# Reworked staging and sending of gated token rows on GpSimd: four row slots, one step per choice, and a new schedule for the last three quads

A Trainium2 kernel in raw Bass, reviewed for correctness before it was run.

## The reference

~~~python
import numpy as np
import jax
import jax.numpy as jnp
def _softmax(x, axis=-1):
    return jax.nn.softmax(x, axis=axis)
def _gelu(x):
    return jax.nn.gelu(x, approximate=True)
def _silu(x):
    return jax.nn.silu(x)
def _sigmoid(x):
    return jax.nn.sigmoid(x)
def _layernorm(x, axis=-1, eps=1e-05):
    m = jnp.mean(x, axis=axis, keepdims=True)
    v = jnp.var(x, axis=axis, keepdims=True)
    return (x - m) / jnp.sqrt(v + eps)
def _scatter_add(tgt, idx, src, axis=0):
    return tgt.at[idx].add(src)
def _segment_sum(src, seg, n):
    return jax.ops.segment_sum(src, seg, n)
kernel_name = 'mk_xattn_ffn_d1_seqx_r8_b61e9e'
def setup_inputs(seed: int=0):
    np.random.seed(seed)
    _w = jnp.asarray
    def _rec_inputs():
        import jax
        import jax.numpy as jnp
        _rk = jax.random.key(seed)
        x = -0.0002928 + 1 * jax.random.normal(jax.random.fold_in(_rk, 1), (64, 128, 128), jnp.float32)
        _lenS = 128 - jax.random.randint(jax.random.fold_in(_rk, 7), (64,), 0, max(1, 128 // 4) + 1, jnp.int32)
        _lenS2 = 120 - jax.random.randint(jax.random.fold_in(_rk, 8), (64,), 0, max(1, 120 // 4) + 1, jnp.int32)
        _ctx_1024P = jax.random.normal(jax.random.fold_in(_rk, 11), (64, 16, 128), jnp.float32)
        _ctx_1024c = jax.random.dirichlet(jax.random.fold_in(_rk, 511), 0.3 * jnp.ones((16,), jnp.float32), (64, 120))
        _ctx_1024t = jnp.einsum('bsk,bkd->bsd', _ctx_1024c, _ctx_1024P)
        _ctx_1024t = _ctx_1024t * jax.lax.rsqrt(jnp.mean(jnp.square(_ctx_1024t)) + 1e-12) * 0.953939
        ctx_1024 = -1.39393e-06 + 0.999914 * (_ctx_1024t + 0.3 * jax.random.normal(jax.random.fold_in(_rk, 611), (64, 120, 128), jnp.float32))
        return (x, ctx_1024)
    x, ctx_1024 = _rec_inputs()
    def _L0_xattn_setup():
        import jax, jax.numpy as jnp
        import numpy as np
        D_MODEL = 128
        HEAD = 16
        D_K = D_MODEL // HEAD
        key = jax.random.key(seed)
        ks = jax.random.split(key, 11)
        B, S = (2, 256)
        scale = 1.0 / np.sqrt(D_MODEL)
        inp = {'q': jax.random.normal(ks[0], (B, S, D_MODEL), dtype=jnp.float32), 'k': jax.random.normal(ks[1], (B, S, D_MODEL), dtype=jnp.float32), 'v': jax.random.normal(ks[2], (B, S, D_MODEL), dtype=jnp.float32), 'wq': jax.random.normal(ks[3], (D_MODEL, D_MODEL), dtype=jnp.float32) * scale, 'bq': jnp.zeros((D_MODEL,), dtype=jnp.float32), 'wk': jax.random.normal(ks[4], (D_MODEL, D_MODEL), dtype=jnp.float32) * scale, 'bk': jnp.zeros((D_MODEL,), dtype=jnp.float32), 'wv': jax.random.normal(ks[5], (D_MODEL, D_MODEL), dtype=jnp.float32) * scale, 'bv': jnp.zeros((D_MODEL,), dtype=jnp.float32), 'wo': jax.random.normal(ks[6], (D_MODEL, D_MODEL), dtype=jnp.float32) * scale, 'bo': jnp.zeros((D_MODEL,), dtype=jnp.float32)}
        return inp
    _L0_xattn_all = _L0_xattn_setup()
    _L0_xattn_in = {k: v for k, v in _L0_xattn_all.items() if k in ('wq', 'bq', 'wk', 'bk', 'wv', 'bv', 'wo', 'bo')}
    del _L0_xattn_all
    def _L0_ffn_setup():
        import jax, jax.numpy as jnp
        import numpy as np
        TOP_K = 2
        NUM_EXPERTS = 8
        DIM = 128
        HIDDEN = 352
        BS, SLEN = (2, 128)
        def _grouped_ffn(x, w1, w2, w3, counts):
            num_experts = w1.shape[0]
            ends = jnp.cumsum(counts)
            starts = ends - counts
            t = jnp.arange(x.shape[0])
            out = jnp.zeros((x.shape[0], w2.shape[-1]), x.dtype)
            for e in range(num_experts):
                m = ((t >= starts[e]) & (t < ends[e])).astype(x.dtype)[:, None]
                xe = x * m
                h = jax.nn.silu(xe @ w1[e]) * (xe @ w3[e])
                out = out + h @ w2[e] * m
            return out
        key = jax.random.key(seed)
        k = jax.random.split(key, 5)
        std = 0.02
        return {'x': jax.random.normal(k[0], (BS, SLEN, DIM), jnp.float32), 'gate_w': jax.random.normal(k[1], (NUM_EXPERTS, DIM), jnp.float32) * std, 'expert_bias': jnp.zeros((NUM_EXPERTS,), jnp.float32), 'w1': jax.random.normal(k[2], (NUM_EXPERTS, DIM, HIDDEN), jnp.float32) * std, 'w2': jax.random.normal(k[3], (NUM_EXPERTS, HIDDEN, DIM), jnp.float32) * std, 'w3': jax.random.normal(k[4], (NUM_EXPERTS, DIM, HIDDEN), jnp.float32) * std}
    _L0_ffn_all = _L0_ffn_setup()
    _L0_ffn_in = {k: v for k, v in _L0_ffn_all.items() if k in ('gate_w', 'expert_bias', 'w1', 'w2', 'w3')}
    del _L0_ffn_all
    return {'x': x, 'ctx_1024': ctx_1024, 'L0_xattn_wq': _L0_xattn_in['wq'], 'L0_xattn_bq': _L0_xattn_in['bq'], 'L0_xattn_wk': _L0_xattn_in['wk'], 'L0_xattn_bk': _L0_xattn_in['bk'], 'L0_xattn_wv': _L0_xattn_in['wv'], 'L0_xattn_bv': _L0_xattn_in['bv'], 'L0_xattn_wo': _L0_xattn_in['wo'], 'L0_xattn_bo': _L0_xattn_in['bo'], 'L0_ffn_gate_w': _L0_ffn_in['gate_w'], 'L0_ffn_expert_bias': _L0_ffn_in['expert_bias'], 'L0_ffn_w1': _L0_ffn_in['w1'], 'L0_ffn_w2': _L0_ffn_in['w2'], 'L0_ffn_w3': _L0_ffn_in['w3']}
def reference(x, ctx_1024, L0_xattn_wq, L0_xattn_bq, L0_xattn_wk, L0_xattn_bk, L0_xattn_wv, L0_xattn_bv, L0_xattn_wo, L0_xattn_bo, L0_ffn_gate_w, L0_ffn_expert_bias, L0_ffn_w1, L0_ffn_w2, L0_ffn_w3):
    import jax
    import jax.numpy as jnp
    def _L0_xattn_ref(q, k, v, wq, bq, wk, bk, wv, bv, wo, bo):
        import jax, jax.numpy as jnp
        import numpy as np
        D_MODEL = 128
        HEAD = 16
        D_K = D_MODEL // HEAD
        B, S, _ = q.shape
        def proj(x, w, b):
            y = x @ w.T + b
            return y.reshape(B, -1, HEAD, D_K).transpose(0, 2, 1, 3)
        qh, kh, vh = (proj(q, wq, bq), proj(k, wk, bk), proj(v, wv, bv))
        scores = jnp.einsum('bhqd,bhkd->bhqk', qh, kh) / jnp.sqrt(jnp.float32(D_K))
        probs = jax.nn.softmax(scores, axis=-1)
        ctx = jnp.einsum('bhqk,bhkd->bhqd', probs, vh)
        concat = ctx.transpose(0, 2, 1, 3).reshape(B, S, D_MODEL)
        return concat @ wo.T + bo
    def _L0_ffn_ref(x, gate_w, expert_bias, w1, w2, w3):
        import jax, jax.numpy as jnp
        import numpy as np
        TOP_K = 2
        NUM_EXPERTS = 8
        DIM = 128
        HIDDEN = 352
        BS, SLEN = (2, 128)
        def _grouped_ffn(x, w1, w2, w3, counts):
            num_experts = w1.shape[0]
            ends = jnp.cumsum(counts)
            starts = ends - counts
            t = jnp.arange(x.shape[0])
            out = jnp.zeros((x.shape[0], w2.shape[-1]), x.dtype)
            for e in range(num_experts):
                m = ((t >= starts[e]) & (t < ends[e])).astype(x.dtype)[:, None]
                xe = x * m
                h = jax.nn.silu(xe @ w1[e]) * (xe @ w3[e])
                out = out + h @ w2[e] * m
            return out
        bs, slen, dim = x.shape
        num_experts = gate_w.shape[0]
        xf = x.reshape(bs * slen, dim)
        scores = jax.nn.softmax((xf @ gate_w.T).astype(jnp.float32), axis=-1)
        _, sel = jax.lax.top_k(scores + expert_bias, TOP_K)
        top_scores = jnp.take_along_axis(scores, sel, axis=1).reshape(-1)
        sel_flat = sel.reshape(-1)
        counts = jnp.zeros((num_experts,), jnp.int32).at[sel_flat].add(1)
        order = jnp.argsort(sel_flat, stable=True)
        top_scores_sorted = top_scores[order]
        token_idx = order // TOP_K
        routed = xf[token_idx] * top_scores_sorted[:, None].astype(xf.dtype)
        routed_out = _grouped_ffn(routed, w1, w2, w3, counts)
        out = jnp.zeros_like(xf).at[token_idx].add(routed_out)
        return out.reshape(bs, slen, dim)
    x = x + _L0_xattn_ref(_layernorm(x, axis=-1), ctx_1024, ctx_1024, L0_xattn_wq, L0_xattn_bq, L0_xattn_wk, L0_xattn_bk, L0_xattn_wv, L0_xattn_bv, L0_xattn_wo, L0_xattn_bo)
    x = x + _L0_ffn_ref(_layernorm(x, axis=-1), L0_ffn_gate_w, L0_ffn_expert_bias, L0_ffn_w1, L0_ffn_w2, L0_ffn_w3)
    return x
_drawn_inputs = setup_inputs
def setup_inputs(seed=0):
    import zlib
    import numpy as np
    out = dict(_drawn_inputs(seed))
    spreads = {'L0_xattn_bq': (0.0, 0.374),
     'L0_xattn_bk': (0.0, 0.8),
     'L0_xattn_bv': (0.0, 0.1),
     'L0_xattn_bo': (0.0, 0.1),
     'L0_ffn_expert_bias': (0.0, 0.8)}
    factors = {'L0_ffn_gate_w': 8.0, 'L0_ffn_w1': 8.0, 'L0_ffn_w2': 8.0, 'L0_ffn_w3': 8.0}
    for name, (base, spread) in spreads.items():
        noise = np.random.default_rng([zlib.crc32(name.encode()), seed]).standard_normal(out[name].shape)
        drawn = base * np.exp(spread * noise) if base else spread * noise
        out[name] = jnp.asarray(drawn.astype(out[name].dtype))
    for name, factor in factors.items():
        out[name] = (out[name] * factor).astype(out[name].dtype)
    return out
~~~

## The kernel before

This version passed the check below.

Parts that the change does not touch are left out, as marked.

~~~python
from collections import namedtuple
from contextlib import ExitStack
import concourse.bass as bass
from concourse import mybir
F32 = mybir.dt.float32
F32R = mybir.dt.float32r
BF16 = mybir.dt.bfloat16
I32 = mybir.dt.int32
U32 = mybir.dt.uint32
ALU = mybir.AluOpType
ACT = mybir.ActivationFunctionType
AX = mybir.AxisListType
P = 128
HEADS = 16
EPS = 1e-5
def due(n):
    return not isinstance(n, int) or n > 0
def at(step, i, count, first=0):
    if first <= i < count:
        step(i)
def build(nc, x, ctx_in, wqT, bq, wkT, bk, wvT, bv, woT, bo, gateT, ebias, w1, w2, w3, out):
    B, S, D = x.shape
    K = ctx_in.shape[1]
    DH = D // HEADS
    E, _, HID = w1.shape
    T = B * S
    SCALE = float(DH) ** -0.5
    QUADS, PAIRS, HALVES = B // 4, B // 2, 2 * B
    HC = (HID + P - 1) // P
    CHUNK = [min(P, HID - c * P) for c in range(HC)]
    EARLY = QUADS * 3 // 4
    PART = EARLY, QUADS - EARLY
    T_OF = [4 * S * n for n in PART]
    CAP = [n + P for n in T_OF]
    NT_OF = [2 * n // P + E - 1 for n in T_OF]
    NT, NT0 = sum(NT_OF), NT_OF[0]
    assert NT0 <= P
    SPARE = (E - 1) * P
    ROW = D + 1
    NOWHERE = 4 * T
    VW = 32
    B_Q = HEADS
    assert S == P and D == P and HEADS == 16 and DH == 8 and B % 4 == 0
    xs_dram = [nc.dram_tensor(f"expert_rows{i}", [E * n + SPARE, ROW], F32, kind="Internal").ap()
               for i, n in enumerate(CAP)]
    qk_dram = nc.dram_tensor("head_rows", [2, P, 4 * P + 4 * K], F32, kind="Internal").ap()
    nm_dram = nc.dram_tensor("maxima", [2, 2 * B_Q * P], F32, kind="Internal").ap()
    y_dram = [nc.dram_tensor(f"expert_results{i}", [2 * n, D], F32, kind="Internal").ap()
              for i, n in enumerate(T_OF)]
    table_dram = nc.dram_tensor("tile_table", [2, 2, P], I32, kind="Internal").ap()
    with ExitStack() as stack:
        def sb(name, shape, dt=F32):
            return stack.enter_context(nc.sbuf_tensor(name, shape, dt))
        def ps(name, shape, dt=F32):
            return stack.enter_context(nc.psum_tensor(name, shape, dt))
        names = iter(range(10 ** 6))
        def sem(name):
            return stack.enter_context(nc.semaphore(name))
# ... lines 59 to 70 left out
        minus_half = sb("minus_half", [P, 1])
        place_of = sb("place_of", [P, B, 2], I32)
        padding = sb("padding", [P, ROW])
        x_s, c_s = sb("x_s", [P, 3, 2 * D]), sb("c_s", [P, 3, 2 * D])
        x2 = sb("x2", [P, B, D])
# ... lines 76 to 82 left out
        QH, QL, KH, KL = slice(0, 2 * P), slice(2 * P, 4 * P), slice(4 * P, 4 * P + 2 * K), slice(4 * P + 2 * K, 4 * P + 4 * K)
        qs, ks = sb("qs", [P, 3, 4, 2, 2, P], F32R), sb("ks", [P, 3, 4, 2 * K], F32R)
        v1 = sb("v1", [P, 8 * HEADS * VW])
        nm, nm_s = sb("nm", [P, 2, 2 * HEADS]), sb("nm_s", [2 * HEADS, 2, P], F32R)
        pT = sb("pT", [P, 2048])
        uT = sb("uT", [P, 4 * P])
        rden, on, onT = sb("rden", [P, 16, 2]), sb("on", [P, 2, D]), sb("onT", [P, 2 * P])
        xn2, xn2T = sb("xn2", [P, 2, 4, D]), sb("xn2T", [P, 4 * P])
        lmax, ex, esum, rsum = sb("lmax", [P, 4]), sb("ex", [P, 4, E]), sb("esum", [P, 4]), sb("rsum", [P, 4])
        prb, biased = sb("prb", [P, 4, E]), sb("biased", [P, 4, E])
        top, topi = sb("top", [P, 4, 8]), sb("topi", [P, 4, 8], U32)
        chosen = sb("chosen", [P, 2, 5, 2, E], BF16)
        gate_w, gates = sb("gate_w", [P, 4, 2, E]), sb("gates", [P, 2, 4, 2])
        row_of = sb("row_of", [P, 2, 5, E])
        place_w, places = sb("place_w", [P, 4, 2, E]), sb("places", [P, 2, 4, 2], I32)
        rows = sb("rows", [P, 2, 2, ROW])
        second_row = sb("second_row", [P, E]); big = sb("big", [P, 4000])
        region_less = sb("region_less", [P, 2, E])
        upto_e = sb("upto_e", [P, E, E])
        cnt, ntile, jump = sb("cnt", [P, E], I32), sb("ntile", [P, E], I32), sb("jump", [P, E])
        part, upto = sb("part", [P, E, E]), sb("upto", [P, E])
        tvec, passed, skip = sb("tvec", [P, 1]), sb("passed", [P, 1]), sb("skip", [P, 1])
        passes, skips = sb("passes", [P, E]), sb("skips", [P, E])
        tile_col = sb("tile_col", [P, 2, 2], I32)
        ends = sb("ends", [1, 2, E], I32)
        t_exp, t_row = sb("t_exp", [1, 8 + (NT + 3) // 4 * 4], I32), sb("t_row", [1, NT], I32)
        NX = 12
        old_q = qs[:, :, :, :, :, :].rearrange("p r s e b q -> p r (s e b q)").bitcast(F32)
        xs = old_q[:, 2, 0:NX * ROW].rearrange("p (q r) -> p q r", q=NX)
        xsT_h, xsT_l = (qk[:, n, 0:4 * P].rearrange("p (q t) -> p q t", q=4) for n in range(2))
        free = 0
# ... lines 114 to 119 left out
        y_s = v1[:, free:free + 4 * D].rearrange("p (q d) -> p q d", q=4)
        LG, YB = 4, 4
        both = old_q[:, 0:2, :].rearrange("p r n -> p (r n)").rearrange("p (y g k d) -> p y g k d", y=YB, g=LG, k=2)
        score_b, turned_b = ps("score_b", [P, 2, 512]), ps("turned_b", [P, 2, 512])
        u_b, m_a, m_b, m_c = (ps(n, [P, 512]) for n in ("u_b", "m_a", "m_b", "m_c"))
        h1_b, h3_b = (score_b[:, 0, :], score_b[:, 1, :]), (turned_b[:, 0, :], turned_b[:, 1, :])
        hT_b, y_b = m_a, u_b
        def xT_b(t):
            return score_b[:, 1, t * P:t * P + P] if t < 2 else turned_b[:, 1, 0:P] if t == 2 else m_c[:, 0:P]
        weights, ffn_weights, consts = sem("weights"), sem("ffn_weights"), sem("consts")
        late_weights, cleared_q, cleared_v = sem("late_weights"), sem("cleared_q"), sem("cleared_v")
        ready, bo_p, bo_ready = (sem(n) for n in ("ready", "bo_p", "bo_ready"))
        spare_r, linked = sem("spare_r"), sem("linked")
        weights_h, weights_l = sem("weights_h"), sem("weights_l")
        piece_in = [sem(f"piece_in{n}") for n in range(2)]
        ATTENTION = ("stats1 var1 eps1 mean1 rstd1 shift1 xn xbo T T_e qk qh ql kh kl v v_e S max mT nm_e ST exp PV "
                     "U back rden on onT onT_e O x2 stats2 var2 eps2 mean2 rstd2 shift2 xn2 xn2T xn2T_e logits "
                     "lmax lsub ex esum rsum prb biased top topi chosen gate_w gates pos row_of place_w places "
                     "rows placed").split()
        c = namedtuple("Attention", ATTENTION)(*[sem("a_" + n) for n in ATTENTION])
        x_in, c_in = [sem(f"x_in{n}") for n in range(3)], [sem(f"c_in{n}") for n in range(3)]
        qk_out, nm_out, nm_in = sem("qk_out"), sem("nm_out"), sem("nm_in")
        stacked_q, stacked_k = sem("stacked_q"), sem("stacked_k")
        scat = [sem(f"scat{n}") for n in range(2)]
        table, ended, padded, pad_rows = sem("table"), sem("ended"), sem("padded"), sem("pad_rows")
        counted, table_out = sem("counted"), sem("table_out")
        EXPERTS = "xT xT_h xT_l h act hid hT hT_e y y_e".split()
        f = namedtuple("Experts", EXPERTS)(*[sem("f_" + n) for n in EXPERTS])
        tile_in = [sem(f"tile_in{n}") for n in range(NX)]
        tile_out = [sem(f"tile_out{n}") for n in range(4)]
        y_in = [sem(f"y_in{n}") for n in range(YB)]
        added, total, stored = sem("added"), sem("total"), [sem(f"stored{n}") for n in range(YB)]
        block = stack.enter_context(nc.Block())
        N_WEIGHTS, N_LATE, N_CONSTS, N_READY = 7, 5, 18, 3
        PIECES = 2 * E
        STACK_Q, STACK_K = 16 * 6, 16 * 3
        def piece(n):
            e = n // 2
            cols = slice(e * HID, e * HID + HID)
            return (w1, w1_h[:, cols], w1_l[:, cols], e) if n % 2 == 0 else (w3, w3_h[:, cols], w3_l[:, cols], e)
        def tile(step, t):
            if 0 <= t < NT:
                step(t, t % 4)
        def three_passes(eng, out, lhs, rhs, **where):
# ... lines 164 to 166 left out
            return eng.matmul(out, ll, rh, start=False, stop=True, **where)
        def settled(eng):
            eng.nop(nofuse=True)
        @block.sync
        def _(eng):
# ... lines 172 to 228 left out
            for dst, src in ((bo_b, bo), (eb_b, ebias)):
                n = src.shape[0]
                eng.dma_start(dst[:, :], src.rearrange("(a n) -> a n", a=1).broadcast_to((P, n))).then_inc(late_weights, 16)
            def later(n):
                if 2 <= n < 2 + HC:
# ... lines 234 to 237 left out
                if 5 <= n < 5 + E - 1:
                    if n == 5:
                        eng.wait_ge(pad_rows, 2)
                    for i in range(2):
                        r = E * CAP[i] + (n - 5) * P
                        eng.dma_start(xs_dram[i][r:r + P, :], padding[:, :]).then_inc(spare_r, 16)
            for n in range(-6, QUADS + 6):
                at(write_rows, 2 * n + 6, PAIRS)
# ... lines 246 to 266 left out
                    eng.dma_start(xs_dram[i][bass.ds(row, P), :], padding[:, :]).then_inc(padded, 16)
            def write_table(i):
                n, first = NT_OF[i], NT0 * i
                eng.wait_ge(counted, 2 * (i + 1))
                eng.wait_ge(linked, 1)
                for k in range(2):
                    eng.dma_start(table_dram[i, k].rearrange("(p a) -> p a", a=1), tile_col[:, i, k:k + 1]
                                  ).then_inc(table_out, 16)
                eng.wait_ge(table_out, 32 * (i + 1))
                for k, dst in enumerate((t_row[0:1, first:first + n], t_exp[0:1, 4 + first:4 + first + n])):
                    eng.dma_start(dst, table_dram[i, k:k + 1, 0:n]).then_inc(table, 16)
            def tiles_ready(i):
                for h in range(2):
                    eng.wait_ge(scat[h], 16 * 4 * sum(PART[:i + 1]))
                eng.wait_ge(padded, 16 * E * (i + 1))
                eng.wait_ge(spare_r, 16 * 2 * (E - 1))
                eng.wait_ge(table, 32 * (i + 1))
            def tile_load(t, q):
                i = t >= NT0
                if t == 0: eng.wait_ge(c.ST, HALVES - 8)
                if due(t - NX + 1):
                    eng.wait_ge(f.xT, t - NX + 1)
                    eng.wait_ge(tile_out[q], ((t - NX) // 4 + 1) * 16)
                row = eng.value_load(t_row[0:1, t:t + 1], min_val=0, max_val=E * CAP[i] + SPARE - P)
                eng.dma_start(xs[:, t % NX, :], xs_dram[i][bass.ds(row, P), :]).then_inc(tile_in[t % NX], 16)
            def results_there(i):
                for q in range(4):
                    eng.wait_ge(tile_out[q], 16 * ((sum(NT_OF[:i + 1]) - q + 3) // 4))
            def y_load(n):
                q, i = n % YB, n >= EARLY
                if n < YB: eng.wait_ge(c.ST, HALVES)
                if due(n - YB + 1): eng.wait_ge(total, n - YB + 1)
                first = (n - EARLY * i) * LG
                src = y_dram[i].rearrange("(p b k) d -> p b k d", p=P, k=2)[:, first:first + LG, :, :]
                eng.dma_start(both[:, q, :, :, :], src).then_inc(y_in[q], 16)
            pad_ends(0)
            write_table(0)
            tiles_ready(0)
            for t in range(NT):
                if t == NT0 - 30:
                    write_table(1)
# ... lines 308 to 313 left out
                if n == 0:
                    results_there(0)
                if n >= 0 and n % 2 == 0:
                    at(y_load, n // 2, EARLY)
            results_there(1)
# ... lines 319 to 321 left out
        def _(eng):
# ... lines 323 to 341 left out
            const(eng.affine_select(out=upto_e[:, :, :], in_=upto_e[:, :, :], compare_op=ALU.is_ge, fill=0.0,
                                    base=0, pattern=[[1, E], [-1, E]], channel_multiplier=0))
            for i, dst in enumerate((row_of[:, 1, 4, :], second_row[:, :])):
                const(eng.iota(dst, [[CAP[i], E]], base=0, channel_multiplier=0, allow_small_or_imprecise_dtypes=True))
            for i, dst in enumerate((place_of[:, 0:4 * EARLY, :], place_of[:, 4 * EARLY:B, :])):
                const(eng.iota(dst, [[2, 4 * PART[i]], [1, 2]], base=0, channel_multiplier=2 * 4 * PART[i]))
            const(eng.iota(tvec[:, :], [[1, 1]], base=0, channel_multiplier=1,
                           allow_small_or_imprecise_dtypes=True))
# ... lines 350 to 352 left out
            eng.memset(padding[:, 0:D], 0.0).then_inc(pad_rows, 1)
            eng.memset(padding[:, D:ROW].bitcast(I32), NOWHERE).then_inc(pad_rows, 1)
            def clear_values(p):
                part = v1[:, p * 2 * HEADS * VW:(p + 1) * 2 * HEADS * VW]
                eng.memset(part, 0.0).then_inc(cleared_v, 1)
                eng.wait_ge(cleared_v, 2 * p + 1)
                settled(eng)
                eng.memset(part.rearrange("p (n w) -> p n w", w=VW)[:, :, DH:DH + 1], 1.0).then_inc(cleared_v, 1)
            def rstd(m, var, used, eps, mean, rstd_, shift, mv, ve, mn, rs, sh):
                def run(n):
                    h = n % 2
                    eng.wait_ge(var, m * n + m)
                    if due(m * n - m): eng.wait_ge(used, m * n - m)
                    settled(eng)
                    eng.tensor_scalar(ve[:, h, :], mv[:, h, :, 1], EPS, None, ALU.add).then_inc(eps, 1)
                    eng.tensor_scalar(mn[:, h, :], mv[:, h, :, 0], -1.0, None, ALU.mult).then_inc(mean, 1)
                    eng.wait_ge(eps, n + 1)
                    eng.tensor_tensor(rs[:, h, :], ve[:, h, :], minus_half[:, :].broadcast_to((P, m)),
                                      ALU.pow).then_inc(rstd_, 1)
                    eng.wait_ge(rstd_, n + 1)
                    eng.wait_ge(mean, n + 1)
                    settled(eng)
                    eng.tensor_tensor(sh[:, h, :], mn[:, h, :], rs[:, h, :], ALU.mult).then_inc(shift, 1)
                return run
            def keep_input(p):
                if p == 0:
                    eng.wait_ge(bo_ready, 1)
                eng.wait_ge(x_in[p % 3], 16 * (p // 3 + 1))
                settled(eng)
                eng.tensor_tensor(x2[:, 2 * p:2 * p + 2, :], x_s[:, p % 3, :].rearrange("p (b d) -> p b d", b=2),
                                  bo_sum[:, :].unsqueeze(1).broadcast_to((P, 2, D)), ALU.add).then_inc(c.xbo, 1)
            def gated_rows(b):
                n, u, h = b // 4, b % 4, b % 2
                eng.wait_ge(c.gates, n + 1)
                eng.wait_ge(c.xn2, b + 1)
                if due(b - h): eng.wait_ge(scat[h], 16 * (b - h))
                settled(eng)
                eng.tensor_tensor(rows[:, h, :, 0:D], xn2[:, n % 2, u:u + 1, :].broadcast_to((P, 2, D)),
                                  gates[:, n % 2, u, :].unsqueeze(2).broadcast_to((P, 2, D)), ALU.mult).then_inc(c.rows, 1)
                eng.tensor_copy(rows[:, h, :, D:ROW].bitcast(I32),
                                place_of[:, b:b + 1, :].rearrange("p a k -> p k a")).then_inc(c.placed, 1)
            def send(b, k):
                n, u, h = b // 4, b % 4, b % 2
                if k == 0:
                    eng.wait_ge(c.places, n + 1)
                    eng.wait_ge(c.rows, b + 1)
                    eng.wait_ge(c.placed, b + 1)
                    settled(eng)
                eng.indirect_dma_start(
                    xs_dram[n >= EARLY], bass.IndirectOffsetOnAxis(ap=places[:, n % 2, u, k:k + 1], axis=0),
                    rows[:, h, k, :], None).then_inc(scat[h], 16)
            def scatter(b):
                gated_rows(b)
                send(b, 0)
                send(b, 1)
            rstd1 = rstd(2, c.var1, c.xn, c.eps1, c.mean1, c.rstd1, c.shift1, mv1, ve1, mn1, rs1, sh1)
            rstd2 = rstd(4, c.var2, c.xn2, c.eps2, c.mean2, c.rstd2, c.shift2, mv2, ve2, mn2, rs2, sh2)
            for n in range(-6, QUADS - 2):
                at(keep_input, 2 * n + 9, PAIRS)
                at(keep_input, 2 * n + 10, PAIRS)
                at(rstd1, 2 * n + 10, PAIRS)
                at(clear_values, 2 * n + 10, 4)
                at(scatter, 4 * n - 4, B)
                at(scatter, 4 * n - 3, B)
                at(scatter, 4 * n - 2, B)
                at(scatter, 4 * n - 1, B)
                at(rstd2, n + 1, QUADS)
                at(rstd1, 2 * n + 11, PAIRS)
                at(clear_values, 2 * n + 11, 4)
            def results(t, q):
                i = t >= NT0
                eng.wait_ge(f.y_e, t + 1)
                if t < NX: eng.wait_ge(tile_in[t], 16)
                settled(eng)
                where = xs[:, t % NX, D:ROW].bitcast(I32)
                eng.indirect_dma_start(
                    y_dram[i], bass.IndirectOffsetOnAxis(ap=where, axis=0), y_s[:, q, :], None,
                    bounds_check=2 * T_OF[i] - 1, oob_is_err=False).then_inc(tile_out[q], 16)
            def part_of_sending(n):
                b, part = divmod(n, 3)
                if part == 0:
                    gated_rows(b)
                else:
                    send(b, part - 1)
            for r in range(-2, NT + 2):
                tile(results, r - 2)
                if r == 5:
                    rstd2(QUADS - 1)
                for n, first in ((QUADS - 3, -2), (QUADS - 2, 22), (QUADS - 1, 46)):
                    if r in range(first, first + 24, 2):
                        part_of_sending(12 * n + (r - first) // 2)
        @block.vector
        def _(eng):
            def clear_queries(p):
                eng.memset(qs[:, p, :, :, :, :].bitcast(F32), 0.0).then_inc(cleared_q, 1)
            clear_queries(0)
            eng.wait_ge(weights, 16 * N_WEIGHTS)
            for dst, src in ((wq_p, wq_s), (wk_p, wk_s)):
                eng.tensor_scalar(dst[:, :].rearrange("p (h d e) -> p h e d", e=2, d=DH),
                                  src[:, :].rearrange("p (h e d) -> p h e d", e=2, d=DH),
                                  SCALE if src is wq_s else 1.0, None, ALU.mult).then_inc(ready, 1)
            eng.tensor_scalar(bqs_s[:, :], bq_s[:, :], SCALE, None, ALU.mult).then_inc(ready, 1)
            eng.wait_ge(bo_p, 1)
            eng.tensor_tensor(bo_sum[:, :], bo_b[:, :], m_c[:, 0:D], ALU.add).then_inc(bo_ready, 1)
            def stats1(b):
                p, u = b // 2, b % 2
                eng.wait_ge(x_in[p % 3], 16 * (p // 3 + 1))
                if due(b - 3): eng.wait_ge(c.var1, b - 3)
                settled(eng)
                eng.bn_stats(st1[:, b % 4, :], x_s[:, p % 3, u * D:u * D + D]).then_inc(c.stats1, 1)
            def var1(b):
                p, u = b // 2, b % 2
                eng.wait_ge(c.stats1, b + 1)
                if due(p - 1): eng.wait_ge(c.shift1, p - 1)
                settled(eng)
                eng.bn_aggr(mv1[:, p % 2, u, :], st1[:, b % 4, :]).then_inc(c.var1, 1)
            def low_q(p):
# ... lines 470 to 492 left out
            def divide(m):
                eng.wait_ge(c.rden, m + 1)
                if due(m): eng.wait_ge(c.onT, m)
                eng.tensor_tensor(on[:, :, :].rearrange("p b (t j d) -> p (b t) j d", j=2, d=DH),
                                  o_all[:, :, 0:2 * DH + 2].rearrange("p t (j e) -> p t j e", j=2)[:, :, :, 0:DH],
                                  rden[:, :, :].unsqueeze(3).broadcast_to((P, 16, 2, DH)), ALU.mult).then_inc(c.on, 1)
            def residual(m):
                eng.wait_ge(c.O, m + 1)
# ... lines 501 to 503 left out
            def stats2(b):
                eng.wait_ge(c.x2, b // 2 + 1)
                if due(b - 3): eng.wait_ge(c.var2, b - 3)
                settled(eng)
                eng.bn_stats(st2[:, b % 4, :], x2[:, b, :]).then_inc(c.stats2, 1)
            def var2(b):
                n, u = b // 4, b % 4
                eng.wait_ge(c.stats2, b + 1)
                if due(n - 1): eng.wait_ge(c.shift2, n - 1)
                settled(eng)
                eng.bn_aggr(mv2[:, n % 2, u, :], st2[:, u, :]).then_inc(c.var2, 1)
            logit = m_b[:, 0:4 * E].rearrange("p (b e) -> p b e", e=E)
            def over_e(a):
                return a.unsqueeze(2).broadcast_to((P, 4, E))
            def logit_max(n):
                eng.wait_ge(c.logits, n + 1)
# ... lines 520 to 533 left out
            def probabilities(n):
                eng.wait_ge(c.rsum, n + 1)
                if due(n): eng.wait_ge(c.gate_w, n)
                eng.tensor_tensor(prb[:, :, :], ex[:, :, :], over_e(rsum[:, :]), ALU.mult).then_inc(c.prb, 1)
            def bias(n):
                eng.wait_ge(c.prb, n + 1)
                if due(n): eng.wait_ge(c.topi, 4 * n)
                eng.tensor_tensor(biased[:, :, :], prb[:, :, :], eb_b[:, :].unsqueeze(1).broadcast_to((P, 4, E)),
                                  ALU.add).then_inc(c.biased, 1)
            def best(b):
                eng.wait_ge(c.biased, b // 4 + 1)
                if due(b - 3): eng.wait_ge(c.topi, b - 3)
                settled(eng)
                eng.max(top[:, b % 4, :], biased[:, b % 4, :]).then_inc(c.top, 1)
            def best_index(b):
                eng.wait_ge(c.top, b + 1)
                if due(b // 4): eng.wait_ge(c.chosen, b // 4)
                settled(eng)
                eng.max_index(topi[:, b % 4, :], top[:, b % 4, :], biased[:, b % 4, :]).then_inc(c.topi, 1)
            def one_hot(n):
                eng.wait_ge(c.topi, 4 * n + 4)
                if due(n - 1): eng.wait_ge(c.pos, n - 1)
                if due(n - 1): eng.wait_ge(c.place_w, n - 1)
                eng.tensor_tensor(
                    chosen[:, n % 2, 0:4, :, :],
                    iota_e[:, :].unsqueeze(1).unsqueeze(1).broadcast_to((P, 4, 2, E)),
                    topi[:, :, 0:2].unsqueeze(3).broadcast_to((P, 4, 2, E)), ALU.is_equal).then_inc(c.chosen, 1)
            def gate_parts(n):
                eng.wait_ge(c.chosen, n + 1)
                if due(n): eng.wait_ge(c.gates, n)
                eng.tensor_tensor(gate_w[:, :, :, :], chosen[:, n % 2, 0:4, :, :],
                                  prb[:, :, :].unsqueeze(2).broadcast_to((P, 4, 2, E)), ALU.mult).then_inc(c.gate_w, 1)
            def gate_sums(n):
                eng.wait_ge(c.gate_w, n + 1)
                if due(4 * n - 4): eng.wait_ge(c.rows, 4 * n - 4)
                eng.tensor_reduce(gates[:, n % 2, :, :], gate_w[:, :, :, :], AX.X, ALU.add).then_inc(c.gates, 1)
            def rank(n):
                h = n % 2
                eng.wait_ge(c.pos, n + 1)
                if due(n): eng.wait_ge(c.row_of, n)
                if due(n - 1): eng.wait_ge(c.place_w, n - 1)
                eng.tensor_tensor(
                    row_of[:, h, :, :], m_b[:, 4 * E:9 * E].rearrange("p (b e) -> p b e", e=E),
                    (second_row[:, :] if n == EARLY else row_of[:, 1 - h, 4, :]).unsqueeze(1).broadcast_to((P, 5, E)),
                    ALU.add).then_inc(c.row_of, 1)
            def place_parts(n):
                h = n % 2
                eng.wait_ge(c.row_of, n + 1)
                if due(n): eng.wait_ge(c.places, n)
                eng.tensor_tensor(place_w[:, :, :, :], chosen[:, h, 0:4, :, :],
                                  row_of[:, h, 0:4, :].unsqueeze(2).broadcast_to((P, 4, 2, E)),
                                  ALU.mult).then_inc(c.place_w, 1)
            def place_sums(n):
                eng.wait_ge(c.place_w, n + 1)
                for h in range(2):
                    if due(n - 1): eng.wait_ge(scat[h], 64 * (n - 1))
                with nc.allow_low_precision(reason="row numbers are whole and below 2**24"):
                    eng.tensor_reduce(places[:, n % 2, :, :], place_w[:, :, :, :], AX.X, ALU.add).then_inc(c.places, 1)
            def low_part(n):
                _, high, low, _ = piece(n)
                eng.wait_ge(weights_h, n + 1)
                eng.tensor_tensor(low, w_in[:, n % 2, :], high, ALU.subtract).then_inc(weights_l, 1)
            made = [0]
            def link(ins):
                ins.then_inc(linked, 1)
                made[0] += 1
                eng.wait_ge(linked, made[0])
            def sums(out, parts):
                link(eng.tensor_reduce(out, parts, AX.X, ALU.add))
            def tile_counts(i):
                last = sum(PART[:i + 1])
                eng.wait_ge(c.row_of, last)
                final = row_of[:, (last - 1) % 2, 4, :]
                eng.tensor_copy(ends[:, i, :], final[0:1, :]).then_inc(ended, 1)
                link(eng.tensor_tensor(cnt[:, :], final, region_less[:, i, :], ALU.subtract))
                link(eng.tensor_scalar(ntile[:, :], cnt[:, :], P.bit_length() - 1, None, ALU.logical_shift_right))
                link(eng.tensor_scalar(jump[:, :], ntile[:, :], -float(P), float(CAP[i]), ALU.mult, ALU.add))
                link(eng.tensor_tensor(part[:, :, :], upto_e[:, :, :],
                                       ntile[:, :].unsqueeze(1).broadcast_to((P, E, E)), ALU.mult))
                sums(upto[:, :], part[:, :, :])
            def tile_rows(i):
                link(eng.tensor_tensor(passes[:, :], tvec[:, :].broadcast_to((P, E)), upto[:, :], ALU.is_ge))
                link(eng.tensor_tensor(skips[:, :], passes[:, :], jump[:, :], ALU.mult))
                sums(skip[:, :], skips[:, :])
                sums(passed[:, :], passes[:, :])
                eng.scalar_tensor_tensor(out=tile_col[:, i, 0:1], in0=tvec[:, :], scalar=float(P),
                                         in1=skip[:, :], op0=ALU.mult, op1=ALU.add).then_inc(counted, 1)
                eng.tensor_scalar(tile_col[:, i, 1:2], passed[:, :], float(E - 1), None, ALU.min).then_inc(counted, 1)
            link(eng.memset(t_exp[:, :], 0))
            for n in range(-6, QUADS - 1):
# ... lines 624 to 683 left out
            def gated(t, q):
                h = q % 2
                eng.wait_ge(f.act, t + 1)
                if due(t - 1): eng.wait_ge(f.hT, t - 1)
                eng.tensor_tensor(hid[:, h, :], h3_b[h][:, 0:HID], act[:, h, :], ALU.mult).then_inc(f.hid, 1)
            def hidden(t, q):
                h = q % 2
# ... lines 691 to 710 left out
            def last_quads(r):
# ... lines 712 to 717 left out
                if r == 4:
                    for b in range(B - 4, B):
                        var2(b)
                for n, first in ((QUADS - 2, 6), (QUADS - 1, 26)):
                    if r == first:
                        logit_max(n)
                        logit_shift(n)
                    if r == first + 2:
                        ex_sum(n)
                        share(n)
                    if r == first + 3:
                        probabilities(n)
                        bias(n)
                    if r in (first + 4, first + 5):
                        b = 4 * n + 2 * (r - first - 4)
                        best(b)
                        best(b + 1)
                    if r in (first + 6, first + 7):
                        b = 4 * n + 2 * (r - first - 6)
                        best_index(b)
                        best_index(b + 1)
                    if r == first + 8:
                        one_hot(n)
                        gate_parts(n)
                    if r == first + 10:
                        rank(n)
                        place_parts(n)
                    if r == first + 11:
                        gate_sums(n)
                        place_sums(n)
# ... lines 748 to 780 left out
            residual(2 * n)
            for r in range(NT + 2):
                if r == 1: residual(PAIRS - 1)
                tile(gated, r)
                tile(tokens_low, r + 2)
                tile(hidden, r - 1)
                last_quads(r)
                if r >= NT0 + 9 and (r - NT0 - 9) % 2 == 0:
                    at(add_up, (r - NT0 - 9) // 2, EARLY)
            for n in range(EARLY, QUADS):
                add_up(n)
        @block.scalar
        def _(eng):
# ... lines 794 to 813 left out
            def values(p):
                part = 2 * HEADS * VW
                eng.wait_ge(c.v, p + 1)
                eng.wait_ge(cleared_v, min(2 * p + 2, 8))
                if due(4 * p - 12): eng.wait_ge(c.PV, 4 * p - 12)
                eng.activation(
                    v1[0:K, p % 4 * part:p % 4 * part + part].rearrange("k (n w) -> k n w", w=VW)[:, :, 0:DH],
                    m_a[0:K, 0:2 * D].rearrange("k (n d) -> k n d", d=DH), ACT.Copy).then_inc(c.v_e, 1)
            def shifts(p):
# ... lines 823 to 829 left out
                               turned_b[0:K, :, :], ACT.Exp).then_inc(c.exp, 1)
            def context(m):
                eng.wait_ge(c.PV, 4 * m + 4)
                if due(m): eng.wait_ge(c.back, m)
                eng.activation(uT[:, :], u_b[:, :], ACT.Copy).then_inc(c.U, 1)
            def heads(m):
                eng.wait_ge(c.onT, m + 1)
                if due(m): eng.wait_ge(c.O, m)
                eng.activation(onT[:, :], m_c[:, 0:2 * P], ACT.Copy).then_inc(c.onT_e, 1)
            def normalise2(b):
                n, u, h = b // 4, b % 4, b // 4 % 2
                eng.wait_ge(c.shift2, n + 1)
                if due(b - 7): eng.wait_ge(c.rows, b - 7)
                if due(n - 1): eng.wait_ge(c.xn2T, n - 1)
                eng.activation(xn2[:, h, u, :], x2[:, b, :], ACT.Identity, bias=sh2[:, h, u:u + 1],
                               scale=rs2[:, h, u:u + 1]).then_inc(c.xn2, 1)
            def normed(n):
                eng.wait_ge(c.xn2T, n + 1)
                if due(n): eng.wait_ge(c.logits, n)
                eng.activation(xn2T[:, :], m_b[:, :], ACT.Copy).then_inc(c.xn2T_e, 1)
            def router(n):
                eng.wait_ge(c.lsub, n + 1)
                eng.activation(ex[:, :, :], ex[:, :, :], ACT.Exp).then_inc(c.ex, 1)
            def high_part(n):
                _, high, _, _ = piece(n)
# ... lines 855 to 914 left out
            tile(tokens_high, 1)
            for r in range(NT + 2):
                tile(silu, r)
                if r == 0: heads(PAIRS - 1)
# ... lines 919 to 935 left out
                if r == 27: router(m)
                if r >= NT0 + 10 and (r - NT0 - 10) % 2 == 0:
                    at(store, (r - NT0 - 10) // 2, EARLY)
            for n in range(EARLY, QUADS):
# ... lines 940 to 943 left out
        def _(eng):
            eng.wait_ge(consts, N_CONSTS)
            eng.wait_ge(late_weights, 16 * N_LATE)
            eng.matmul(m_c[:, 0:D], bv_s[:, 0:1].broadcast_to((P, P)), wo_s[:, :],
                       start=True, stop=True).then_inc(bo_p, 1)
            eng.wait_ge(bo_ready, 1)
            def keep_clock_up(n, into=m_c):
                for _ in range(n):
                    eng.matmul(into[:, :], ones[:, :], ones[:, 0:1].broadcast_to((P, 512)), start=True, stop=True)
            def turn_inputs(p):
                eng.wait_ge(c_in[p % 3], 16 * (p // 3 + 1))
# ... lines 955 to 976 left out
            def scores(g):
# ... lines 978 to 981 left out
                if due(g): eng.wait_ge(c.max, g)
                keep_clock_up(16 if g == 0 else 1, score_b[:, 0, :])
                for n in range(4):
                    s, e = 2 * h + n // 2, n % 2
# ... lines 986 to 1025 left out
            def turn_back(m):
                eng.wait_ge(c.U, m + 1)
                if due(m): eng.wait_ge(c.on, m)
                if m % 2 == 0:
                    if due(m // 2 - 1): eng.wait_ge(c.lsub, m // 2 - 1)
                else:
                    if due((m - 3) // 2): eng.wait_ge(c.row_of, (m - 3) // 2)
                for a in range(4):
                    ins = eng.transpose(m_b[:, a * P:a * P + P], uT[:, a * P:a * P + P], ident[:, :])
                ins.then_inc(c.back, 1)
            def turn_normed(n):
                eng.wait_ge(c.xn2, 4 * n + 4)
                eng.wait_ge(c.on, min(2 * n + 4, PAIRS))
                if due(n): eng.wait_ge(c.row_of, n)
                for u in range(4):
                    ins = eng.transpose(m_b[:, u * P:u * P + P], xn2[:, n % 2, u, :], ident[:, :])
                ins.then_inc(c.xn2T, 1)
            def logits(n):
# ... lines 1044 to 1133 left out
            def up(t, q):
                h = q % 2
                eng.wait_ge(f.xT_l, 3 if t == 1 else t + 1)
                if due(t - 1): eng.wait_ge(f.hid, t - 1)
                e = expert(t, t - q)
# ... lines 1139 to 1181 left out
def kernel(**inputs):
# ... lines 1183 to 1195 left out
    for name, value in laid.items():
        a = np.ascontiguousarray(value)
        arrays[f"in_{name}"] = a
        args[name] = nc.dram_tensor(f"in_{name}", a.shape, mybir.dt.from_np(a.dtype), kind="ExternalInput").ap()
    out = nc.dram_tensor("out_0", laid["x"].shape, F32, kind="ExternalOutput").ap()
# ... lines 1201 to 1204 left out
~~~

## The change

The change gives each of the four token blocks of a quad its own slot in `rows` and its own `scat` semaphore, and builds each of a token's two gated rows separately. In the main loop the next row is prepared before the previous one is sent, so GpSimd need not stand waiting for its own writes. For the last three quads, two blocks are sent before the expert loop and the remaining rows go out one every fourth tile. Small memsets to `spacer` are issued between them.

~~~diff
--- before.py
+++ after.py
@@ -94,10 +94,10 @@
         chosen = sb("chosen", [P, 2, 5, 2, E], BF16)
         gate_w, gates = sb("gate_w", [P, 4, 2, E]), sb("gates", [P, 2, 4, 2])
         row_of = sb("row_of", [P, 2, 5, E])
         place_w, places = sb("place_w", [P, 4, 2, E]), sb("places", [P, 2, 4, 2], I32)
-        rows = sb("rows", [P, 2, 2, ROW])
-        second_row = sb("second_row", [P, E]); big = sb("big", [P, 4000])
+        rows = sb("rows", [P, 4, 2, ROW])
+        second_row, spacer = sb("second_row", [P, E]), sb("spacer", [P, 32])
         region_less = sb("region_less", [P, 2, E])
         upto_e = sb("upto_e", [P, E, E])
         cnt, ntile, jump = sb("cnt", [P, E], I32), sb("ntile", [P, E], I32), sb("jump", [P, E])
         part, upto = sb("part", [P, E, E]), sb("upto", [P, E])
@@ -128,9 +128,9 @@
             return score_b[:, 1, t * P:t * P + P] if t < 2 else turned_b[:, 1, 0:P] if t == 2 else m_c[:, 0:P]
         weights, ffn_weights, consts = sem("weights"), sem("ffn_weights"), sem("consts")
         late_weights, cleared_q, cleared_v = sem("late_weights"), sem("cleared_q"), sem("cleared_v")
         ready, bo_p, bo_ready = (sem(n) for n in ("ready", "bo_p", "bo_ready"))
-        spare_r, linked = sem("spare_r"), sem("linked")
+        spare_r, linked, spaced = sem("spare_r"), sem("linked"), sem("spaced")
         weights_h, weights_l = sem("weights_h"), sem("weights_l")
         piece_in = [sem(f"piece_in{n}") for n in range(2)]
         ATTENTION = ("stats1 var1 eps1 mean1 rstd1 shift1 xn xbo T T_e qk qh ql kh kl v v_e S max mT nm_e ST exp PV "
                      "U back rden on onT onT_e O x2 stats2 var2 eps2 mean2 rstd2 shift2 xn2 xn2T xn2T_e logits "
@@ -139,9 +139,9 @@
         c = namedtuple("Attention", ATTENTION)(*[sem("a_" + n) for n in ATTENTION])
         x_in, c_in = [sem(f"x_in{n}") for n in range(3)], [sem(f"c_in{n}") for n in range(3)]
         qk_out, nm_out, nm_in = sem("qk_out"), sem("nm_out"), sem("nm_in")
         stacked_q, stacked_k = sem("stacked_q"), sem("stacked_k")
-        scat = [sem(f"scat{n}") for n in range(2)]
+        scat = [sem(f"scat{n}") for n in range(4)]
         table, ended, padded, pad_rows = sem("table"), sem("ended"), sem("padded"), sem("pad_rows")
         counted, table_out = sem("counted"), sem("table_out")
         EXPERTS = "xT xT_h xT_l h act hid hT hT_e y y_e".split()
         f = namedtuple("Experts", EXPERTS)(*[sem("f_" + n) for n in EXPERTS])
@@ -275,10 +275,10 @@
                 eng.wait_ge(table_out, 32 * (i + 1))
                 for k, dst in enumerate((t_row[0:1, first:first + n], t_exp[0:1, 4 + first:4 + first + n])):
                     eng.dma_start(dst, table_dram[i, k:k + 1, 0:n]).then_inc(table, 16)
             def tiles_ready(i):
-                for h in range(2):
-                    eng.wait_ge(scat[h], 16 * 4 * sum(PART[:i + 1]))
+                for u in range(4):
+                    eng.wait_ge(scat[u], 32 * sum(PART[:i + 1]))
                 eng.wait_ge(padded, 16 * E * (i + 1))
                 eng.wait_ge(spare_r, 16 * 2 * (E - 1))
                 eng.wait_ge(table, 32 * (i + 1))
             def tile_load(t, q):
@@ -380,31 +380,39 @@
                 eng.wait_ge(x_in[p % 3], 16 * (p // 3 + 1))
                 settled(eng)
                 eng.tensor_tensor(x2[:, 2 * p:2 * p + 2, :], x_s[:, p % 3, :].rearrange("p (b d) -> p b d", b=2),
                                   bo_sum[:, :].unsqueeze(1).broadcast_to((P, 2, D)), ALU.add).then_inc(c.xbo, 1)
-            def gated_rows(b):
-                n, u, h = b // 4, b % 4, b % 2
-                eng.wait_ge(c.gates, n + 1)
-                eng.wait_ge(c.xn2, b + 1)
-                if due(b - h): eng.wait_ge(scat[h], 16 * (b - h))
-                settled(eng)
-                eng.tensor_tensor(rows[:, h, :, 0:D], xn2[:, n % 2, u:u + 1, :].broadcast_to((P, 2, D)),
-                                  gates[:, n % 2, u, :].unsqueeze(2).broadcast_to((P, 2, D)), ALU.mult).then_inc(c.rows, 1)
-                eng.tensor_copy(rows[:, h, :, D:ROW].bitcast(I32),
-                                place_of[:, b:b + 1, :].rearrange("p a k -> p k a")).then_inc(c.placed, 1)
+            def gated_row(b, k):
+                n, u = b // 4, b % 4
+                if k == 0:
+                    eng.wait_ge(c.gates, n + 1)
+                    eng.wait_ge(c.xn2, b + 1)
+                    if due(n): eng.wait_ge(scat[u], 32 * n)
+                    settled(eng)
+                eng.tensor_tensor(rows[:, u, k, 0:D], xn2[:, n % 2, u, :],
+                                  gates[:, n % 2, u, k:k + 1].broadcast_to((P, D)), ALU.mult).then_inc(c.rows, 1)
+            def placed_row(b, k):
+                eng.tensor_copy(rows[:, b % 4, k, D:ROW].bitcast(I32), place_of[:, b, k:k + 1]).then_inc(c.placed, 1)
             def send(b, k):
-                n, u, h = b // 4, b % 4, b % 2
+                n, u = b // 4, b % 4
                 if k == 0:
                     eng.wait_ge(c.places, n + 1)
-                    eng.wait_ge(c.rows, b + 1)
-                    eng.wait_ge(c.placed, b + 1)
-                    settled(eng)
+                eng.wait_ge(c.rows, 2 * b + k + 1)
+                eng.wait_ge(c.placed, 2 * b + k + 1)
+                settled(eng)
                 eng.indirect_dma_start(
                     xs_dram[n >= EARLY], bass.IndirectOffsetOnAxis(ap=places[:, n % 2, u, k:k + 1], axis=0),
-                    rows[:, h, k, :], None).then_inc(scat[h], 16)
+                    rows[:, u, k, :], None).then_inc(scat[u], 16)
             def scatter(b):
-                gated_rows(b)
+                if b % 4 == 0:
+                    gated_row(b, 0)
+                    placed_row(b, 0)
+                gated_row(b, 1)
                 send(b, 0)
+                placed_row(b, 1)
+                if b % 4 < 3:
+                    gated_row(b + 1, 0)
+                    placed_row(b + 1, 0)
                 send(b, 1)
             rstd1 = rstd(2, c.var1, c.xn, c.eps1, c.mean1, c.rstd1, c.shift1, mv1, ve1, mn1, rs1, sh1)
             rstd2 = rstd(4, c.var2, c.xn2, c.eps2, c.mean2, c.rstd2, c.shift2, mv2, ve2, mn2, rs2, sh2)
             for n in range(-6, QUADS - 2):
@@ -427,21 +435,29 @@
                 where = xs[:, t % NX, D:ROW].bitcast(I32)
                 eng.indirect_dma_start(
                     y_dram[i], bass.IndirectOffsetOnAxis(ap=where, axis=0), y_s[:, q, :], None,
                     bounds_check=2 * T_OF[i] - 1, oob_is_err=False).then_inc(tile_out[q], 16)
-            def part_of_sending(n):
-                b, part = divmod(n, 3)
-                if part == 0:
-                    gated_rows(b)
-                else:
-                    send(b, part - 1)
-            for r in range(-2, NT + 2):
+            def send_alone(b, k):
+                gated_row(b, k)
+                placed_row(b, k)
+                send(b, k)
+            def space():
+                if due(spaces[0]): eng.wait_ge(spaced, spaces[0])
+                eng.memset(spacer[:, :], 0.0).then_inc(spaced, 1)
+                spaces[0] += 1
+            first, sends = 4 * (QUADS - 3), 2 * 4 * 3
+            scatter(first)
+            scatter(first + 1)
+            placed, spaces = 4, [0]
+            for r in range(2, NT + 2):
                 tile(results, r - 2)
+                if placed < sends: space()
                 if r == 5:
                     rstd2(QUADS - 1)
-                for n, first in ((QUADS - 3, -2), (QUADS - 2, 22), (QUADS - 1, 46)):
-                    if r in range(first, first + 24, 2):
-                        part_of_sending(12 * n + (r - first) // 2)
+                if r % 4 == 0 and placed < sends:
+                    send_alone(first + placed // 2, placed % 2)
+                    space()
+                    placed += 1
         @block.vector
         def _(eng):
             def clear_queries(p):
                 eng.memset(qs[:, p, :, :, :, :].bitcast(F32), 0.0).then_inc(cleared_q, 1)
@@ -564,9 +580,9 @@
                 eng.tensor_tensor(gate_w[:, :, :, :], chosen[:, n % 2, 0:4, :, :],
                                   prb[:, :, :].unsqueeze(2).broadcast_to((P, 4, 2, E)), ALU.mult).then_inc(c.gate_w, 1)
             def gate_sums(n):
                 eng.wait_ge(c.gate_w, n + 1)
-                if due(4 * n - 4): eng.wait_ge(c.rows, 4 * n - 4)
+                if due(4 * n - 4): eng.wait_ge(c.rows, 8 * n - 8)
                 eng.tensor_reduce(gates[:, n % 2, :, :], gate_w[:, :, :, :], AX.X, ALU.add).then_inc(c.gates, 1)
             def rank(n):
                 h = n % 2
                 eng.wait_ge(c.pos, n + 1)
@@ -584,10 +600,10 @@
                                   row_of[:, h, 0:4, :].unsqueeze(2).broadcast_to((P, 4, 2, E)),
                                   ALU.mult).then_inc(c.place_w, 1)
             def place_sums(n):
                 eng.wait_ge(c.place_w, n + 1)
-                for h in range(2):
-                    if due(n - 1): eng.wait_ge(scat[h], 64 * (n - 1))
+                for u in range(4):
+                    if due(n - 1): eng.wait_ge(scat[u], 32 * (n - 1))
                 with nc.allow_low_precision(reason="row numbers are whole and below 2**24"):
                     eng.tensor_reduce(places[:, n % 2, :, :], place_w[:, :, :, :], AX.X, ALU.add).then_inc(c.places, 1)
             def low_part(n):
                 _, high, low, _ = piece(n)
@@ -838,9 +854,9 @@
                 eng.activation(onT[:, :], m_c[:, 0:2 * P], ACT.Copy).then_inc(c.onT_e, 1)
             def normalise2(b):
                 n, u, h = b // 4, b % 4, b // 4 % 2
                 eng.wait_ge(c.shift2, n + 1)
-                if due(b - 7): eng.wait_ge(c.rows, b - 7)
+                if due(b - 7): eng.wait_ge(c.rows, 2 * b - 14)
                 if due(n - 1): eng.wait_ge(c.xn2T, n - 1)
                 eng.activation(xn2[:, h, u, :], x2[:, b, :], ACT.Identity, bias=sh2[:, h, u:u + 1],
                                scale=rs2[:, h, u:u + 1]).then_inc(c.xn2, 1)
             def normed(n):
~~~

## The check

The check is the build for the chip, then a run in the instruction-level simulator with its race detector on. The run must end, and the outputs must be finite and agree with the reference within bounds. The ways it can end:

A. it passes
B. a data race: two accesses to the same memory (SBUF, PSUM or DRAM) that nothing orders, a PSUM bank conflict among them
C. a semaphore race: a wait that different increments can meet, or an increment or clear that is not ordered with a wait and can change what the wait sees
D. deadlock or hang: instructions wait on each other for ever, whether the build finds the cycle, the simulator stops, or the run times out
E. NaN or inf turns up in an output or on the way
F. wrong values: finite, but they differ from the reference by more than the check allows
G. a read of memory that was never written or still holds another tile's data, or an access out of bounds
H. the build refuses the kernel: no space, an operand or instruction that the hardware rules do not allow, or a check of the builder such as low-precision accumulation
I. the chip stops the program with an error

## The review, before the run

Sizes: B=64, QUADS=16, EARLY=12, NT0=103, NT=142. The main loop scatters blocks 0..51. The tail handles 52..63.

**Space and shapes.** `rows` grows to 4128 bytes per partition, but the 16000-byte `big` goes away. Three semaphores are added; the visible total is about 133. `gates[..., k:k+1].broadcast_to((P, D))` and the `[P,1]` int32 copy are well formed.

**scat counts.** Each `scat[u]` receives two DMAs per quad, so 32. `gated_row` waits `32 * n`, `place_sums` waits `32 * (n - 1)` and `tiles_ready` waits `32 * sum(PART[:i + 1])`. All are right. Sends of quad n on slot u start only after `32 * n` has been seen, so a later DMA cannot fill an earlier count.

**rows and placed in the main loop.** Increments come in the order (b,0), (b,1), (b+1,0), and so on. `send` waits `2 * b + k + 1` on both semaphores. In `scatter(b)`, `send(b, 1)` follows the prefetch of (b+1,0), but 2b+2 is still the right number. At b%4==3 nothing is prefetched, so each quad is closed. `gate_sums` at `8 * n - 8` and `normalise2` at `2 * b - 14` are the old counts doubled, and they are right if every row increments exactly once.

**Tail.** This deserves the least trust. `first` is 52. After `scatter(52)`, `c.rows` has reached 107: (52,0), (52,1), (53,0) on top of 104. `scatter(53)` adds (53,1) as 108. Since 53%4 is 1, `if b % 4 < 3:` also runs `gated_row(54, 0)` and `placed_row(54, 0)`, giving 109.

The loop then starts with `placed = 4`. Its first call, at r=4, is `send_alone(54, 0)`, which runs `gated_row` and `placed_row` for (54,0) again. These are increments 110.

`send(54, 0)` waits for 109 on each semaphore, and the prefetch already met that. Nothing makes the indirect DMA wait for the second write of `rows[:, 2, 0, :]`. The `nop` in `settled` is no completion fence, and the only `space()` near it comes after the send. The Trainium skill's GPSIMD page says consecutive Pool instructions need a semaphore wait for cross-core reads, and this reader is a DMA. The kernel itself guards Pool writes this way everywhere, as in `rstd`, `clear_values` and `send`.

The first duplicate rewrites identical values, but the count stays one ahead. (54,1) is increment 111 while its send waits for 110. Every later send through (63,1) can therefore read a row still being written, or the slot's contents from the previous quad.

The early count also weakens other engines' waits. `normalise2(63)` and `gate_sums(15)` wait for 112, meant to cover (55,1). The value 112 now arrives with (55,0), so `xn2` can be overwritten while (55,1) still reads it.

**Order of the tail.** The sends before the loop need gates and places of quad 13, which the old code also needed before `results(0)`. Rows of block 55 finish at r=16, as before. Quad 14 starts at r=20, after the vector engine's r=17. Quad 15 starts at r=52, after r=37. The last send is at r=80 instead of 68, comfortably before tile 103 if `tiles_ready(1)` sits near NT0. That line is not shown, so a small chance of a hang remains.

**spacer.** Each memset waits for all earlier ones, and nobody reads the tile. Safe.

**Numerics.** Same products and same placement integers. If Pool program order counted as ordering for its own DMAs, the values could come out right, since the duplicate is idempotent. The author's explicit waits argue against that. The semaphores have one in-order writer each, so this is a data race rather than a semaphore race.

Chances: A 9%, B 80%, C 3%, D 3%, E 0.5%, F 2.5%, G 1%, H 0.7%, I 0.3%.

Forecast: B.

## The result

The version failed with a data race.

~~~text
RaceCondition: Single-core race (core 0)
READ(rows) without proper synchronization with prior op WRITE(rows) which is Pool instruction #586, but this READ is only synchronized with Pool instructions through #583. The current op is SDMA packets on SWDGE queue 0 (qPoolDynamic) engines 0,1,2,3,4,5,6,7,8,9,10,11,12,13,14,15 (#111 on engine 0).
Prior Instruction I-5312 :  PL TensorTensor out=[dt.float32@rows_set+516:[[1032, 128], [1, 128]]] in=[dt.float32@xn2_set+768:[[1024, 128], [1, 128]], dt.float32@gates_set+12:[[16, 128], [0, 128]]] op=AluOpType.mult  update:S[a_rows]++1
Current Instruction I-5320 :  PL DMACopy out=[dt.float32@expert_rows1_set:[[129, 18304], [1, 129]]] in=[dt.float32@rows_set+516:[[1032, 128], [1, 129]], dt.int32@places_set+12:[[16, 128], [1, 1]], R[Pool_last_index_5318]] queue=qPoolDynamic mode=Copy oob_is_err=True cce_op=AluOpType.bypass single_packet=False ant_dge_precooked=False  update:S[scat2]+=16
~~~

## The repair

A later version passed the same check. Against the failing version:

~~~diff
--- before.py
+++ after.py
@@ -396,26 +396,26 @@
                 n, u = b // 4, b % 4
                 if k == 0:
                     eng.wait_ge(c.places, n + 1)
                 eng.wait_ge(c.rows, 2 * b + k + 1)
                 eng.wait_ge(c.placed, 2 * b + k + 1)
                 settled(eng)
                 eng.indirect_dma_start(
                     xs_dram[n >= EARLY], bass.IndirectOffsetOnAxis(ap=places[:, n % 2, u, k:k + 1], axis=0),
                     rows[:, u, k, :], None).then_inc(scat[u], 16)
-            def scatter(b):
+            def scatter(b, ahead=True):
                 if b % 4 == 0:
                     gated_row(b, 0)
                     placed_row(b, 0)
                 gated_row(b, 1)
                 send(b, 0)
                 placed_row(b, 1)
-                if b % 4 < 3:
+                if b % 4 < 3 and ahead:
                     gated_row(b + 1, 0)
                     placed_row(b + 1, 0)
                 send(b, 1)
             rstd1 = rstd(2, c.var1, c.xn, c.eps1, c.mean1, c.rstd1, c.shift1, mv1, ve1, mn1, rs1, sh1)
             rstd2 = rstd(4, c.var2, c.xn2, c.eps2, c.mean2, c.rstd2, c.shift2, mv2, ve2, mn2, rs2, sh2)
             for n in range(-6, QUADS - 2):
                 at(keep_input, 2 * n + 9, PAIRS)
                 at(keep_input, 2 * n + 10, PAIRS)
                 at(rstd1, 2 * n + 10, PAIRS)
@@ -440,19 +440,19 @@
                 gated_row(b, k)
                 placed_row(b, k)
                 send(b, k)
             def space():
                 if due(spaces[0]): eng.wait_ge(spaced, spaces[0])
                 eng.memset(spacer[:, :], 0.0).then_inc(spaced, 1)
                 spaces[0] += 1
             first, sends = 4 * (QUADS - 3), 2 * 4 * 3
             scatter(first)
-            scatter(first + 1)
+            scatter(first + 1, ahead=False)
             placed, spaces = 4, [0]
             for r in range(2, NT + 2):
                 tile(results, r - 2)
                 if placed < sends: space()
                 if r == 5:
                     rstd2(QUADS - 1)
                 if r % 4 == 0 and placed < sends:
                     send_alone(first + placed // 2, placed % 2)
                     space()
~~~

## Which parts matter

Each of these was run through the same check:

- only the part of the repair at lines 405 to 405 (from `def scatter(b):`) of the failing version: failed with a data race, as before
- the repair without its part at lines 412 to 412 (from `if b % 4 < 3:`) of the failing version: failed with a data race, as before
- the repair without its part at lines 449 to 449 (from `scatter(first + 1)`) of the failing version: failed with a data race, as before

## Why

**The fault.** The last `scatter` call before the expert loop prepares a row too many. `scatter(b)` ends a block by preparing the next block's first row:

`if b % 4 < 3:` / `gated_row(b + 1, 0)` / `placed_row(b + 1, 0)`

The main loop stops at block 51, where 51 % 4 = 3, so nothing is left over. The new code then runs `scatter(first)` and `scatter(first + 1)` with `first` = 52. Block 53 has 53 % 4 = 1, so (54,0) is prepared. The loop that follows starts at `placed = 4`, and its first call is `send_alone(54, 0)`, which prepares (54,0) again.

**The count.** `c.rows` and `c.placed` stand at 104 after block 51. (52,0), (52,1), (53,0) and (53,1) bring them to 108, and the prefetched (54,0) to 109. The second preparation of (54,0) is increment 110. `send(54, 0)` waits for `2 * b + k + 1` = 109, which the prefetch already met. Nothing else waits for the second write before the DMA reads the slot.

**The message fits.** In `rows`, offset 516 is 2 × 258, so u = 2 and k = 0. `xn2` offset 768 and `gates` offset 12 give an odd n and u = 2. `expert_rows1` means n ≥ 12, so the row is (54,0) or (62,0).

Before (54,0) there are 108 sends. `results` for tiles 0, 1 and 2 are issued at r = 2, 3 and 4. The DMA at r = 4 is then number 111 counted from zero, as printed, if the left-out Pool lines issue no DMA of their own. The write and the DMA are I-5312 and I-5320, so the write is the second preparation and not the distant prefetch.

**The surplus persists.** (54,1) is increment 111, but its send waits for 110, and so on through (63,1). `normalise2(63)` and `gate_sums(15)` wait for 112, which (55,0) now supplies instead of (55,1). The report names only the first race; the later ones are worked out here and were not shown.

**The repair.** `def scatter(b, ahead=True):`, `and ahead` and `scatter(first + 1, ahead=False)` together skip the prefetch in block 53. The count enters the loop at 108, and (54,0) is written once as increment 109. Every later row then meets its own number, and 112 belongs to (55,1) again. This cures the fault: each send's wait now covers its own write.

The three lines are one change. With the new parameter alone the behaviour is unchanged, and leaving out either the condition or the argument at the call brings the race back. The repair without the new parameter was not run.

The new slots, the `scat` counts and `space()` are unchanged in the later version that passed, so they are not the cause. The runs do not show whether the outputs of the failing version would have been wrong.

## On a chip

Whether it could do harm is open: the Trainium skill's GPSIMD page says a Pool instruction's completion gates only what waits on its semaphore, and the sends from (54,1) on wait for a count that the row before already supplied, but that does not show that the DMA picks up part of the previous quad's row or its place number. The reported send (54,0) itself would probably carry right data, because the second preparation writes the same values. This rests on that page and on the counts in the code; no chip run is shown.

## The review in hindsight

The review was right. The step that decided it was following `c.rows` across the boundary from `scatter(53)` to the new loop: "Since 53%4 is 1, `if b % 4 < 3:` also runs `gated_row(54, 0)` and `placed_row(54, 0)`, giving 109", and then finding that `send_alone(54, 0)` makes 110 while its send still waits for 109. It named the row the tool then reported, and it did not let the identical values of the duplicate excuse the missing order. It also carried the surplus forward to the waits for 112.

One statement is inexact: "the only `space()` near it comes after the send". At r = 4, `if placed < sends: space()` also runs before `send_alone`. That call precedes the second write, so it orders nothing between that write and the DMA, and the conclusion stands.

## What to carry to other kernels

When a software pipeline prepares the next item ahead, check every place where it is left or handed to another loop: each item must be prepared exactly once. One extra increment of a counting semaphore lets every wait for a later count be met one increment early, even when the repeated write stores the same values. Write down the count at the hand-over and compare it with the first wait after it, then with the other engines' waits on the same semaphore.
